# A change to a kernel

A Trainium2 kernel in Tile for eight cores. Each change is traced through the code before it is run; then its result is given, and at the end why.

## The inputs

From the reference program:

~~~python
kernel_name = 'mk_seq_postln_d1_jaxref_r4_ce4fcf'
_drawn_inputs = setup_float32
def setup_float32(seed: int=0):
    np.random.seed(seed)
    _w = jnp.asarray
    def _L0_attn_setup():
        import jax, jax.numpy as jnp
        import numpy as np
        B, N, D = (2, 512, 256)
        H, FD, HD = (16, 16, 64)
        ENC = 128
        EPS = 1e-12
        RD = 4.0
        RRD = 2.0
        R2 = float(np.sqrt(2.0))
        def taylor_exp(x):
            x2 = (x[..., :, None] * x[..., None, :]).reshape(*x.shape[:-1], FD * FD) / R2
            return jnp.concatenate([jnp.ones_like(x[..., :1]), x / RRD, x2 / RD], axis=-1)
        key = jax.random.key(0)
        ks = jax.random.split(key, 7)
        s = 1.0 / np.sqrt(D)
        x = jax.random.normal(ks[0], (B, N, D), dtype=jnp.float32)
        Wq = jax.random.normal(ks[1], (H * FD, D), dtype=jnp.float32) * s
        Wk = jax.random.normal(ks[2], (H * FD, D), dtype=jnp.float32) * s
        Wv = jax.random.normal(ks[3], (H * HD, D), dtype=jnp.float32) * s
        Wk_enc = jax.random.normal(ks[4], (H * FD, D), dtype=jnp.float32) * s
        Wv_enc = jax.random.normal(ks[5], (H * HD, D), dtype=jnp.float32) * s
        Wout = jax.random.normal(ks[6], (D, H * HD), dtype=jnp.float32) * s
        return {'x': x, 'Wq': Wq, 'Wk': Wk, 'Wv': Wv, 'Wk_enc': Wk_enc, 'Wv_enc': Wv_enc, 'Wout': Wout}
    _L0_attn_in = _L0_attn_setup()
    def _L0_ffn_setup():
        import jax, jax.numpy as jnp
        import numpy as np
        E, H, I = (8, 256, 1024)
        B, S = (4, 512)
        key = jax.random.key(0)
        k0, k1, k2, k3 = jax.random.split(key, 4)
        s = 0.02
        return {'hidden_states': jax.random.normal(k0, (B, S, H), dtype=jnp.float32), 'w1': jax.random.normal(k1, (E, H, I), dtype=jnp.float32) * s, 'b1': jnp.zeros((E, I), dtype=jnp.float32), 'w2': jax.random.normal(k2, (E, I, H), dtype=jnp.float32) * s, 'b2': jnp.zeros((E, H), dtype=jnp.float32), 'wr': jax.random.normal(k3, (H, E), dtype=jnp.float32) * s, 'br': jnp.zeros((E,), dtype=jnp.float32)}
    _L0_ffn_in = _L0_ffn_setup()
    _d = {'L0_attn_x': _L0_attn_in['x'], 'L0_attn_Wq': _L0_attn_in['Wq'], 'L0_attn_Wk': _L0_attn_in['Wk'], 'L0_attn_Wv': _L0_attn_in['Wv'], 'L0_attn_Wk_enc': _L0_attn_in['Wk_enc'], 'L0_attn_Wv_enc': _L0_attn_in['Wv_enc'], 'L0_attn_Wout': _L0_attn_in['Wout'], 'L0_ffn_w1': _L0_ffn_in['w1'], 'L0_ffn_b1': _L0_ffn_in['b1'], 'L0_ffn_w2': _L0_ffn_in['w2'], 'L0_ffn_b2': _L0_ffn_in['b2'], 'L0_ffn_wr': _L0_ffn_in['wr'], 'L0_ffn_br': _L0_ffn_in['br']}
    _x0 = _d['L0_attn_x']
    _d['L0_attn_x'] = jax.random.normal(jax.random.fold_in(jax.random.key(0), 1), (8, 512, 256), dtype=_x0.dtype)
    del _x0
    return _d
def setup_float32(seed=0):
    import zlib
    import numpy as np
    out = dict(_drawn_inputs(seed))
    spreads = {'L0_ffn_b1': (0.0, 0.409), 'L0_ffn_b2': (0.0, 0.1), 'L0_ffn_br': (0.0, 0.1)}
    factors = {}
    for name, (base, spread) in spreads.items():
        noise = np.random.default_rng([zlib.crc32(name.encode()), seed]).standard_normal(out[name].shape)
        drawn = base * np.exp(spread * noise) if base else spread * noise
        out[name] = jnp.asarray(drawn.astype(out[name].dtype))
    for name, factor in factors.items():
        out[name] = (out[name] * factor).astype(out[name].dtype)
    return out
def setup_inputs():
    return {k: jnp.asarray(v).astype(jnp.bfloat16) for k, v in setup_float32(0).items()}
~~~

## The kernel

This version passes the check below.

~~~python
from collections import deque
import concourse.bass as bass
from concourse import mybir
from concourse.masks import make_identity
from concourse.replica_groups import PhysicalAddress, get_dma_mask_from_physical, logical_to_physical_core_id
DT = mybir.dt
AF = mybir.ActivationFunctionType
ALU = mybir.AluOpType
BF = DT.bfloat16
F32 = DT.float32
AX = mybir.AxisListType
P = 128
NT = 4
D = 256
H = 16
HD = 64
E = 8
I = 1024
def input_shard_spec():
    return {"L0_attn_x": (("core_a", "core_b", "hbm"), None, None)}
def kernel(tc, ins, outs):
    nc = tc.nc
    out = outs[0]
    from contextlib import ExitStack
    with ExitStack() as st:
        cp = st.enter_context(tc.tile_pool(name="const", bufs=1))
        wk = st.enter_context(tc.tile_pool(name="work", bufs=2))
        ps = st.enter_context(tc.tile_pool(name="psum", bufs=2, space=bass.MemoryType.PSUM))
        body(tc, nc, ins, out, cp, wk, ps)
def body(tc, nc, ins, out, cp, wk, ps):
    V, S, G, T = nc.vector, nc.scalar, nc.gpsimd, nc.tensor
    x_d = ins["L0_attn_x"]
    g = lambda n: ins["L0_" + n][:]
    def ct(shape, dt, name):
        return cp.tile(shape, dt, name=name)
    uid = [0]
    def psS(dt=F32, shape=None):
        uid[0] += 1
        return ps.tile(shape or [P, 1024], dt, name=f"S{uid[0]}", tag="S", bufs=2)
    def psY(dt=F32, shape=None):
        uid[0] += 1
        return ps.tile(shape or [P, 512], dt, name=f"Y{uid[0]}", tag="Y", bufs=3)
    def psM(dt=F32, shape=None):
        uid[0] += 1
        return ps.tile(shape or [P, 512], dt, name=f"M{uid[0]}", tag="M", bufs=1)
    warm = ct([P, 512], BF, "warm")
    wsc = ct([P, 8], F32, "wsc")
    def keep_warm(n, w=512):
        p_ = psY()
        for _ in range(n):
            T.matmul(p_[:, 0:w], lhsT=warm[:, 0:P], rhs=warm[:, 0:w], start=True, stop=True, skip_group_check=True)
    hm = ct([P, 8], F32, "hm")
    V.memset(hm[:], 1.0)
    G.affine_select(hm[:], hm[:], pattern=[[-16, 8]], compare_op=ALU.is_ge, fill=0.0, base=0, channel_multiplier=1)
    G.affine_select(hm[:], hm[:], pattern=[[16, 8]], compare_op=ALU.is_ge, fill=0.0, base=15, channel_multiplier=-1)
    ident = ct([P, P], BF, "ident")
    make_identity(nc, ident[:])
    ones = ct([P, 512], BF, "ones")
    V.memset(ones[:], 1.0)
    tri = ct([P, P], BF, "tri")
    G.affine_select(tri[:], ones[:, 0:P], pattern=[[1, P]], compare_op=ALU.is_ge, fill=0.0, base=0, channel_multiplier=-1)
    tris = ct([P, P], BF, "tris")
    G.affine_select(tris[:], ones[:, 0:P], pattern=[[1, P]], compare_op=ALU.is_ge, fill=0.0, base=-1, channel_multiplier=-1)
    mhalf = ct([P, 1], F32, "mhalf")
    V.memset(mhalf[:], -0.5)
    iota_h = ct([P, 512], DT.float16, "iota_h")
    G.iota(iota_h[:], pattern=[[1, 512]], base=1, channel_multiplier=0, allow_small_or_imprecise_dtypes=True)
    iota8 = ct([P, E], F32, "iota8")
    V.tensor_scalar(iota8[:], iota_h[:, 0:E], -1.0, None, ALU.add)
    cyc = [0]
    def evac(dst, src):
        cyc[0] += 1
        if cyc[0] % 2:
            V.tensor_copy(dst, src)
        else:
            S.copy(dst, src)
    V.memset(warm[:], 0.0)
    S.activation(wsc[:], warm[:, 0:8], AF.Gelu)
    xT = ct([P, 2, 512], BF, "xT")
    wqT = ct([P, 2, D], BF, "wqT")
    wkT = ct([P, 2, D], BF, "wkT")
    wkeT = ct([P, 2, D], BF, "wkeT")
    wvT = ct([P, 2, 1024], BF, "wvT")
    wveT = ct([P, 2, 1024], BF, "wveT")
    WO = ct([P, 8, 272], BF, "WO")
    for d_, s_ in ((xT, x_d[0]), (wqT, g("attn_Wq")), (wkT, g("attn_Wk")), (wkeT, g("attn_Wk_enc")),
                   (wveT, g("attn_Wv_enc")), (wvT, g("attn_Wv")), (WO[:, :, 0:256], g("attn_Wout"))):
        nc.sync.dma_start_transpose(out=d_[:, :, :], in_=s_)
    wo = ct([P, 2, 1024], BF, "wo")
    nc.sync.dma_start(out=wo[:], in_=g("attn_Wout").rearrange("(t p) d -> p t d", p=P))
    w1 = [ct([P, 2, I], BF, f"w1_{e}") for e in range(E)]
    w2 = [ct([P, 8, D], BF, f"w2_{e}") for e in range(E)]
    for e in range(E):
        nc.sync.dma_start(out=w1[e][:], in_=g("ffn_w1")[e].rearrange("(k p) i -> p k i", p=P))
        nc.sync.dma_start(out=w2[e][:], in_=g("ffn_w2")[e].rearrange("(k p) d -> p k d", p=P))
    wr = ct([P, 2, E], BF, "wr")
    nc.scalar.dma_start(out=wr[:], in_=g("ffn_wr").rearrange("(t p) e -> p t e", p=P))
    br_p = ct([P, E], BF, "br_p")
    G.memset(br_p[:], 0.0)
    nc.scalar.dma_start(out=br_p[0:1, :], in_=g("ffn_br").rearrange("(o e) -> o e", o=1))
    b1_p = ct([P, I], BF, "b1_p")
    G.memset(b1_p[:], 0.0)
    nc.scalar.dma_start(out=b1_p[0:E, :], in_=g("ffn_b1"))
    b2_r = ct([P, E, D], BF, "b2_r")
    G.memset(b2_r[:], 0.0)
    nc.scalar.dma_start(out=b2_r[0:1, :, :], in_=g("ffn_b2").rearrange("(o e) d -> o e d", o=1))
    keep_warm(7)
    qf = ct([P, 2, 512], BF, "qf")
    kT = ct([P, 2, 512], BF, "kT")
    keT = ct([P, 2, P], BF, "keT")
    qm = [wk.tile([P, 8, 512], BF, name=f"qm{t}", tag="big") for t in range(2)]
    for t in range(2):
        for w_, d_, n_ in ((wqT, qf, 512), (wkeT, keT, P), (wkT, kT, 512)):
            p_ = psY()
            for dk in range(2):
                T.matmul(p_[:, 0:n_], lhsT=w_[:, dk, t * P:(t + 1) * P], rhs=xT[:, dk, 0:n_], start=dk == 0, stop=dk == 1)
            evac(d_[:, t, :], p_[:, 0:n_])
        for h in range(8):
            V.tensor_scalar(qm[t][:, h, :], qf[:, t, :], hm[:, h:h + 1], None, ALU.mult)
    vt = [ct([P, H, 65], BF, f"v{m}") for m in range(5)]
    vc = [vt[0]] + [ct([P, H, 65], BF, f"vc{m}") for m in range(1, 4)]
    for m in range(5):
        G.memset(vt[m][:, :, 64:65], 1.0)
        p_ = psS()
        w_ = wveT if m == 0 else wvT
        tt = 0 if m == 0 else m - 1
        for hf in range(2):
            for dk in range(2):
                T.matmul(p_[:, hf * 512:(hf + 1) * 512], lhsT=xT[:, dk, tt * P:(tt + 1) * P],
                         rhs=w_[:, dk, hf * 512:(hf + 1) * 512], start=dk == 0, stop=dk == 1)
        evac(vt[m][:, :, 0:64], p_[:].rearrange("p (h e) -> p h e", e=64))
        if 1 <= m <= 3:
            G.tensor_tensor(vc[m][:], vc[m - 1][:], vt[m][:], ALU.add)
    every = ct([P, 8, NT, D], BF, "every")
    G.memset(every[:], 0.0)
    IW = ct([P, 2, 264], BF, "IW")
    lc = ct([P, 2, E], F32, "lc")
    def wout_prep():
        p_ = psM()
        for k in range(8):
            for dk in range(2):
                T.matmul(p_[:, k * E:(k + 1) * E], lhsT=wo[:, dk, k * P:(k + 1) * P], rhs=wr[:, dk, :], start=dk == 0, stop=dk == 1)
        for dk in range(2):
            T.matmul(p_[:, 64:72], lhsT=ones[:, 0:P], rhs=wr[:, dk, :], start=dk == 0, stop=dk == 1)
        T.matmul(p_[:, 72:80], lhsT=ones[:, 0:P], rhs=br_p[:], start=True, stop=True)
        V.tensor_copy(WO[:, :, 256:264], p_[:, 0:64].rearrange("p (k e) -> p k e", e=E))
        V.tensor_copy(lc[:], p_[:, 64:80].rearrange("p (k e) -> p k e", e=E))
        G.memset(IW[:], 0.0)
        for dk in range(2):
            G.tensor_copy(IW[:, dk, dk * P:(dk + 1) * P], ident[:])
            G.tensor_copy(IW[:, dk, 256:264], wr[:, dk, :])
    b1T = ct([P, 8, E], F32, "b1T")
    def b1_prep():
        p_ = psM()
        for m in range(8):
            T.matmul(p_[:, m * E:(m + 1) * E], lhsT=b1_p[:, m * P:(m + 1) * P], rhs=ident[:, 0:E], start=True, stop=True)
        V.tensor_copy(b1T[:], p_[:, 0:64].rearrange("p (k e) -> p k e", e=E))
    ADD1 = (0, 1)
    yn = [wk.tile([P, 1024], BF, name=f"yn{j}", tag="yn", bufs=2) for j in range(NT)]
    x1 = ct([P, NT, D], F32, "x1")
    x1b = ct([P, NT, D], BF, "x1b")
    oh = ct([P, NT, 2, E], BF, "oh")
    gate = ct([P, NT], F32, "gate")
    dl = ct([P, NT], F32, "dl")
    ORDER = (1, 2, 3, 0)
    fill = deque()
    Atiles = {}
    def do_fill(budget):
        while fill and budget > 0:
            c_, f_ = fill.popleft()
            f_()
            budget -= c_
    def score_unit(j, t, m):
        s_ = psS()
        k_ = keT[:, t, :] if m == 0 else kT[:, t, (m - 1) * P:m * P]
        for q_ in range(2):
            T.matmul(s_[:, q_ * 512:(q_ + 1) * 512], lhsT=k_, rhs=qm[t][:, 4 * q_:4 * q_ + 4, j * P:(j + 1) * P],
                     start=True, stop=True)
        uid[0] += 1
        a_ = wk.tile([P, 8, P], BF, name=f"A{uid[0]}", tag="A", bufs=12)
        S.activation(a_[:], s_[:].rearrange("p (h n) -> p h n", n=P), AF.Square, bias=1.0, scale=0.25)
        if j in ADD1:
            V.tensor_scalar(a_[:], a_[:], 1.0, None, ALU.add)
        if m == j + 1:
            G.affine_select(a_[:], a_[:], pattern=[[0, 8], [1, P]], compare_op=ALU.is_ge, fill=0.0, base=0, channel_multiplier=-1)
        Atiles[(j, t, m)] = a_
    def av_group(j, t, half):
        y_ = psY()
        yv = y_[:, 0:260].rearrange("p (h e) -> p h e", e=65)
        h0 = t * 8 + half * 4
        def consts():
            T.matmul(y_[:, 0:260], lhsT=ones[:, 0:P], rhs=vc[j][:, h0:h0 + 4, :], start=True, stop=False, skip_group_check=True)
            T.matmul(y_[:, 0:260], lhsT=tri[:], rhs=vt[j + 1][:, h0:h0 + 4, :], start=False, stop=False, skip_group_check=True)
        if j not in ADD1:
            fill.append((230, consts))
        def head(i_):
            def f():
                for m in range(j + 2):
                    T.matmul(yv[:, i_, :], lhsT=Atiles[(j, t, m)][:, half * 4 + i_, :], rhs=vt[m][:, h0 + i_, :],
                             start=j in ADD1 and m == 0, stop=m == j + 1, skip_group_check=True)
            return f
        for i_ in range(4):
            fill.append((30 * (j + 2), head(i_)))
        def norm():
            z_ = wk.tile([P, 4], F32, name=f"z{j}_{t}_{half}", tag="z", bufs=4)
            V.tensor_scalar(z_[:], yv[:, :, 64], 2e-12, None, ALU.add)
            V.reciprocal(z_[:], z_[:])
            V.tensor_tensor(yn[j][:, h0 * 64:(h0 + 4) * 64].rearrange("p (h e) -> p h e", e=64), yv[:, :, 0:64],
                            z_[:].unsqueeze(2).broadcast_to([P, 4, 64]), ALU.mult)
        fill.append((0, norm))
    def post(j):
        yT = wk.tile([P, 8, P], BF, name=f"yT{j}", tag="yT", bufs=2)
        def tr():
            t_ = psM(BF, [P, 1024])
            for k in range(8):
                T.transpose(t_[:, k * P:(k + 1) * P], yn[j][:, k * P:(k + 1) * P], ident[:])
            V.tensor_copy(yT[:], t_[:].rearrange("p (a b) -> p a b", b=P))
        fill.append((450, tr))
        def proj():
            r_ = psM()
            for dk in range(2):
                T.matmul(r_[:, 0:264], lhsT=xT[:, dk, j * P:(j + 1) * P], rhs=IW[:, dk, :], start=dk == 0, stop=False)
            for k in range(8):
                T.matmul(r_[:, 0:264], lhsT=yT[:, k, :], rhs=WO[:, k, 0:264], start=False, stop=k == 7)
            st_ = wk.tile([P, 6], F32, name=f"st{j}", tag="st", bufs=2)
            mv = wk.tile([P, 2], F32, name=f"mv{j}", tag="mv", bufs=2)
            rs = wk.tile([P, 1], F32, name=f"rs{j}", tag="rs", bufs=2)
            V.bn_stats(st_[:], r_[:, 0:256])
            V.bn_aggr(mv[:], st_[:])
            V.tensor_scalar(rs[:], mv[:, 1:2], 1e-5, None, ALU.add)
            G.tensor_tensor(rs[:], rs[:], mhalf[:], ALU.pow)
            lg = wk.tile([P, E], F32, name=f"lg{j}", tag="lg", bufs=2)
            l2 = wk.tile([P, E], F32, name=f"l2{j}", tag="l2", bufs=2)
            V.tensor_scalar(l2[:], lc[:, 0, :], mv[:, 0:1], None, ALU.mult)
            V.tensor_tensor(lg[:], r_[:, 256:264], l2[:], ALU.subtract)
            V.scalar_tensor_tensor(lg[:], lg[:], rs[:, 0:1], lc[:, 1, :], ALU.mult, ALU.add)
            mx = wk.tile([P, 8], F32, name=f"mx{j}", tag="mx", bufs=2)
            mi = wk.tile([P, 8], DT.uint32, name=f"mi{j}", tag="mi", bufs=2)
            ef = wk.tile([P, 1], F32, name=f"ef{j}", tag="ef", bufs=2)
            V.max(mx[:], lg[:])
            V.max_index(mi[:], mx[:], lg[:])
            V.tensor_copy(ef[:], mi[:, 0:1])
            V.tensor_scalar(oh[:, j, 0, :], iota8[:], ef[:, 0:1], None, ALU.is_equal)
            V.tensor_scalar(oh[:, j, 1, :], iota8[:], ef[:, 0:1], None, ALU.is_gt)
            V.tensor_scalar(x1b[:, j, :], r_[:, 0:256], mv[:, 0:1], rs[:, 0:1], ALU.subtract, ALU.mult)
            V.tensor_scalar(x1[:, j, :], r_[:, 0:256], mv[:, 0:1], rs[:, 0:1], ALU.subtract, ALU.mult)
            V.tensor_tensor(dl[:, j:j + 1], mx[:, 0:1], mx[:, 1:2], ALU.subtract)
        fill.append((1100, proj))
    for j in ORDER:
        for t in range(2):
            for m in range(j + 2):
                score_unit(j, t, m)
                do_fill(500)
            for half in range(2):
                av_group(j, t, half)
        post(j)
        if j == 1:
            wout_prep()
            b1_prep()
    do_fill(1e9)
    keep_warm(8)
    rk = psY()
    cn = psM()
    z32 = warm[:, 0:32]
    T.matmul(rk[:, 0:32], lhsT=ones[:, 0:P], rhs=z32, start=True, stop=False, skip_group_check=True)
    for jj in range(NT):
        j = ORDER[jj]
        T.matmul(cn[:, 0:16], lhsT=ones[:, 0:P], rhs=oh[:, j, :, :], start=jj == 0, stop=jj == NT - 1)
        T.matmul(rk[:, j * E:(j + 1) * E], lhsT=tris[:], rhs=oh[:, j, 0, :], start=False, stop=False, skip_group_check=True)
        for k in range(jj + 1, NT):
            T.matmul(rk[:, ORDER[k] * E:(ORDER[k] + 1) * E], lhsT=ones[:, 0:P], rhs=oh[:, j, 0, :], start=False,
                     stop=jj == NT - 1, skip_group_check=True)
    meta = ct([1, 16], DT.int32, "meta")
    cnf = ct([P, 8], F32, "cnf")
    val = ct([P, NT, E], F32, "val")
    V.tensor_scalar(meta[:, 0:8], cn[0:1, 0:8], 1.0, None, ALU.max)
    V.scalar_tensor_tensor(val[:], rk[:, 0:32].rearrange("p (j e) -> p j e", e=E), 1.0, oh[:, :, 0, :], ALU.add, ALU.mult)
    V.tensor_copy(meta[:, 8:16], cn[0:1, 8:16])
    V.tensor_copy(cnf[:], cn[:, 8:16])
    def setup(eng, specs):
        r = [eng.alloc_register(f"cnt{i_}_{str(eng.engine)[-4:]}") for i_ in range(E)]
        eng.load(r, meta[0:1, 0:E])
        c = [eng.snap(x_, min_val=1, max_val=512) for x_ in r]
        regs = [eng.alloc_register(f"cst{i_}_{str(eng.engine)[-4:]}") for i_ in range(3)]
        for r_, v_ in zip(regs, (1, 512, 2)):
            eng.reg_mov(r_, v_)
        one, w_, two = (eng.snap(r_, min_val=v_, max_val=v_) for r_, v_ in zip(regs, (1, 512, 2)))
        out_ = []
        for si, second in enumerate(specs):
            d2 = (w_, two) if second else (one, one)
            sh = [eng.shape_register(si * E + e) for e in range(E)]
            for h_ in range(2):
                eng.move_shape(sh[4 * h_:4 * h_ + 4], [[(one, c[4 * h_ + e]), d2, (one, one), (one, one)] for e in range(4)])
            out_.append(sh)
        return out_
    (sh_pe,) = setup(T, [False])
    sh_v1, sh_v2 = setup(V, [False, True])
    (sh_a,) = setup(S, [False])
    ro = [V.alloc_register(f"off{i_}") for i_ in range(E)]
    V.load(ro, meta[0:1, E:2 * E])
    o_dve = [V.snap(x_, min_val=0, max_val=512) for x_ in ro]
    def at(shape, name):
        return wk.tile(shape, BF, name=name, tag="A", bufs=12)
    keep_warm(4)
    xes, hts = {}, {}
    pt2 = [at([P, 2, 512], f"PT{s}") for s in range(2)]
    PT = [pt2[s // 2][:, s % 2] for s in range(NT)]
    ysT = ct([P, 2, 1024], BF, "ysT")
    yes = [at([P, 2, 512], f"ye{i_}") for i_ in range(2)]
    pm2 = [at([P, 2, 512], f"Pm{j}") for j in range(2)]
    Pm = [pm2[j // 2][:, j % 2] for j in range(NT)]
    for y_ in yes:
        G.memset(y_[:], 0.0)
    sl8 = ct([P, NT, E], F32, "sl8")
    slot = ct([P, NT], F32, "slot")
    gt = ct([P, NT], F32, "gt")
    def disp(e):
        pe_ = wk.tile([P, NT, 512], BF, name=f"pe{e}", tag="pe", bufs=2)
        s_ = psS(F32, [P, 2, 512])
        for j in range(NT):
            V.tensor_scalar(pe_[:, j, :].shape_from_register(sh_v1[e]), iota_h[:].shape_from_register(sh_v1[e]),
                            val[:, j, e:e + 1], None, ALU.is_equal)
        for k in range(2):
            for j in range(NT):
                T.matmul(s_[:, k, :].shape_from_register(sh_pe[e]), lhsT=x1b[:, j, k * P:(k + 1) * P],
                         rhs=pe_[:, j, :].shape_from_register(sh_pe[e]), start=j == 0, stop=j == NT - 1)
        xe = wk.tile([P, 2, 512], BF, name=f"xe{e}", tag="xe", bufs=2)
        V.tensor_copy(xe[:].shape_from_register(sh_v2[e]), s_[:].shape_from_register(sh_v2[e]))
        xes[e] = xe
    def up(e):
        ht = wk.tile([P, 8, 512], BF, name=f"ht{e}", tag="big", bufs=2)
        hts[e] = ht
        for mp in range(4):
            s_ = psS(F32, [P, 2, 512])
            for mm in range(2):
                m = mp * 2 + mm
                o_ = s_[:, mm, :]
                for k in range(2):
                    T.matmul(o_.shape_from_register(sh_pe[e]), lhsT=w1[e][:, k, m * P:(m + 1) * P],
                             rhs=xes[e][:, k, :].shape_from_register(sh_pe[e]), start=k == 0, stop=k == 1)
                S.activation(ht[:, m, :].shape_from_register(sh_a[e]), o_.shape_from_register(sh_a[e]), AF.Gelu,
                             bias=b1T[:, m, e:e + 1])
    def down(e):
        ye = yes[e % 2]
        for m2 in range(2):
            p_ = psY()
            o_ = p_[:].shape_from_register(sh_pe[e])
            T.matmul(o_, lhsT=b2_r[:, e, m2 * P:(m2 + 1) * P], rhs=ones[:].shape_from_register(sh_pe[e]), start=True, stop=False)
            for k in range(8):
                T.matmul(o_, lhsT=w2[e][:, k, m2 * P:(m2 + 1) * P], rhs=hts[e][:, k, :].shape_from_register(sh_pe[e]),
                         start=False, stop=k == 7)
            V.tensor_copy(ye[:, m2, :].shape_from_register(sh_v1[e]), p_[:].shape_from_register(sh_v1[e]))
        V.tensor_copy(ysT[:, :, bass.ds(o_dve[e], 512)], ye[:])
    def slots():
        V.tensor_tensor(sl8[:], oh[:, :, 0, :], cnf[:].unsqueeze(1).broadcast_to([P, NT, E]), ALU.mult)
        V.tensor_tensor(sl8[:], sl8[:], val[:], ALU.add)
        V.tensor_reduce(slot[:], sl8[:], AX.X, ALU.add)
        for j in range(NT):
            V.tensor_scalar(Pm[j], iota_h[:], slot[:, j:j + 1], None, ALU.is_equal)
        S.activation(gt[:], dl[:], AF.Tanh, scale=0.5)
        V.tensor_scalar(gate[:], gt[:], 0.5, 0.5, ALU.mult, ALU.add)
    def pt_build(s):
        t_ = psM(BF, [P, 1024])
        for j in range(NT):
            T.transpose(t_[:, j * P:(j + 1) * P], Pm[j][:, s * P:(s + 1) * P], ident[:])
        V.tensor_copy(PT[s], t_[:, 0:512])
    disp(0)
    for e in range(E):
        up(e)
        if e + 1 < E:
            disp(e + 1)
        if e == 1:
            slots()
        if 2 <= e < 2 + NT:
            pt_build(e - 2)
        if e:
            down(e - 1)
    down(E - 1)
    ys = at([P, NT, D], "ys")
    for s in range(NT):
        t_ = psY(BF, [P, 1024])
        for dk in range(2):
            T.transpose(t_[:, dk * P:(dk + 1) * P], ysT[:, dk, s * P:(s + 1) * P], ident[:])
        V.tensor_copy(ys[:, s, :], t_[:, 0:256])
    mine = at([P, NT, D], "mine")
    for j in range(NT):
        p_ = psY()
        for s in range(NT):
            T.matmul(p_[:, 0:256], lhsT=PT[s][:, j * P:(j + 1) * P], rhs=ys[:, s, :], start=s == 0, stop=s == NT - 1)
        x2 = wk.tile([P, D], F32, name=f"x2{j}", tag="x2", bufs=2)
        V.scalar_tensor_tensor(x2[:], p_[:, 0:256], gate[:, j:j + 1], x1[:, j, :], ALU.mult, ALU.add)
        st_ = wk.tile([P, 6], F32, name=f"st2{j}", tag="st", bufs=2)
        mv = wk.tile([P, 2], F32, name=f"mv2{j}", tag="mv", bufs=2)
        rs = wk.tile([P, 1], F32, name=f"rs2{j}", tag="rs", bufs=2)
        V.bn_stats(st_[:], x2[:])
        V.bn_aggr(mv[:], st_[:])
        V.tensor_scalar(rs[:], mv[:, 1:2], 1e-5, None, ALU.add)
        G.tensor_tensor(rs[:], rs[:], mhalf[:], ALU.pow)
        V.tensor_scalar(mine[:, j, :], x2[:], mv[:, 0:1], rs[:, 0:1], ALU.subtract, ALU.mult)
    gather(tc, nc, out, mine, every)
def gather(tc, nc, out, mine, every):
    def engines(src, dst):
        mask = get_dma_mask_from_physical(src, dst)
        return mask, bin(mask).count("1")
    with tc.collective(replica_groups=[list(range(8))], shared_outs=[every[:]], sems=NT) as cc:
        for arm in tc.SwitchCoreId([mybir.EngineType.Pool]):
            rank = arm.logical % 8
            base = arm.logical - rank
            phys = [logical_to_physical_core_id(base + r, arm.node_id_4) for r in range(8)]
            root = PhysicalAddress.from_phys(phys[0], node_id=arm.node_id_4)
            if not rank:
                cc.wait_entry_barrier(synchronizes=[])
            for j in range(NT):
                if rank:
                    cc.remote_dma(every[:, rank, j, :], mine[:, j, :], remote_sem=cc.sems[j], pid=root.pnc,
                                  routing_id=root.rid, dma_engine_mask=engines(phys[rank], phys[0])[0])
                else:
                    cc.wait_inc(cc.sems[j], sum(engines(phys[r], phys[0])[1] for r in range(1, 8)),
                                acquire=[every[:, 1:8, j, :]])
    for j in range(NT):
        nc.scalar.dma_start(out=out[0, j * P:(j + 1) * P, :], in_=mine[:, j, :])
        nc.sync.dma_start(out=out[1:8, j * P:(j + 1) * P, :].rearrange("r p d -> p r d"), in_=every[:, 1:8, j, :])
~~~

## The check

Each version is built for the chip and then run in the instruction-level simulator with its race detector on. The run must end, and the outputs must be finite and agree with the reference within bounds. A version can fail by a data race, a semaphore race, a deadlock, NaN or inf, wrong values, a read of memory that it has not written, or a refusal by the build. The simulator fills memory that was never written with NaN and refuses most reads of bytes that still belong to an earlier tile. Tile gives a tile its slot at its first write; tiles of one tag take their slots in the order in which the code first writes them, while other ready work may be reordered; a deadlock over slots is found when the kernel is built. The race detector takes semaphore waits and drains, with what follows from them, as order. Queue order serves between TensorE's matmuls and transposes, except in the row-tile case below; on another engine it does not order a compute instruction's write after an earlier compute instruction's read, whatever the distance. It also counts as data races, when nothing orders them, two engines on one PSUM bank and 32-partition quadrant, reads included; two matmuls from different row tiles of one tiling mode into one bank and quadrant; and two Pool instructions in which different Q7 cores both read or both write the same 16 partitions, the cores being counted from each operand's start partition. A wait on an engine's compute instruction covers its earlier compute instructions. Most reads of SBUF or PSUM bytes last written under another tensor's name are refused, padding included.

## Change 1, to the kernel above

~~~diff
--- before.py
+++ after.py
@@ -25,9 +25,14 @@
     with ExitStack() as st:
         cp = st.enter_context(tc.tile_pool(name="const", bufs=1))
         wk = st.enter_context(tc.tile_pool(name="work", bufs=2))
-        ps = st.enter_context(tc.tile_pool(name="psum", bufs=2, space=bass.MemoryType.PSUM))
-        body(tc, nc, ins, out, cp, wk, ps)
-def body(tc, nc, ins, out, cp, wk, ps):
+        body(tc, nc, ins, out, cp, wk)
+def body(tc, nc, ins, out, cp, wk):
+    with tc.manual_schedule(engines={mybir.EngineType.PE, mybir.EngineType.Activation, mybir.EngineType.DVE}):
+        with tc.tile_pool(name="psum", bufs=1, space=bass.MemoryType.PSUM) as ps:
+            ctx = attention(tc, nc, ins, cp, wk, ps)
+        with tc.tile_pool(name="psum2", bufs=1, space=bass.MemoryType.PSUM) as ps:
+            ffn(tc, nc, out, cp, wk, ps, **ctx)
+def attention(tc, nc, ins, cp, wk, ps):
     V, S, G, T = nc.vector, nc.scalar, nc.gpsimd, nc.tensor
     x_d = ins["L0_attn_x"]
     g = lambda n: ins["L0_" + n][:]
@@ -49,6 +54,7 @@
         p_ = psY()
         for _ in range(n):
             T.matmul(p_[:, 0:w], lhsT=warm[:, 0:P], rhs=warm[:, 0:w], start=True, stop=True, skip_group_check=True)
+    V.memset(warm[:], 0.0)
     hm = ct([P, 8], F32, "hm")
     V.memset(hm[:], 1.0)
     G.affine_select(hm[:], hm[:], pattern=[[-16, 8]], compare_op=ALU.is_ge, fill=0.0, base=0, channel_multiplier=1)
@@ -57,8 +63,6 @@
     make_identity(nc, ident[:])
     ones = ct([P, 512], BF, "ones")
     V.memset(ones[:], 1.0)
-    tri = ct([P, P], BF, "tri")
-    G.affine_select(tri[:], ones[:, 0:P], pattern=[[1, P]], compare_op=ALU.is_ge, fill=0.0, base=0, channel_multiplier=-1)
     tris = ct([P, P], BF, "tris")
     G.affine_select(tris[:], ones[:, 0:P], pattern=[[1, P]], compare_op=ALU.is_ge, fill=0.0, base=-1, channel_multiplier=-1)
     mhalf = ct([P, 1], F32, "mhalf")
@@ -66,15 +70,6 @@
     iota_h = ct([P, 512], DT.float16, "iota_h")
     G.iota(iota_h[:], pattern=[[1, 512]], base=1, channel_multiplier=0, allow_small_or_imprecise_dtypes=True)
     iota8 = ct([P, E], F32, "iota8")
-    V.tensor_scalar(iota8[:], iota_h[:, 0:E], -1.0, None, ALU.add)
-    cyc = [0]
-    def evac(dst, src):
-        cyc[0] += 1
-        if cyc[0] % 2:
-            V.tensor_copy(dst, src)
-        else:
-            S.copy(dst, src)
-    V.memset(warm[:], 0.0)
     S.activation(wsc[:], warm[:, 0:8], AF.Gelu)
     xT = ct([P, 2, 512], BF, "xT")
     wqT = ct([P, 2, D], BF, "wqT")
@@ -109,28 +104,35 @@
     kT = ct([P, 2, 512], BF, "kT")
     keT = ct([P, 2, P], BF, "keT")
     qm = [wk.tile([P, 8, 512], BF, name=f"qm{t}", tag="big") for t in range(2)]
-    for t in range(2):
-        for w_, d_, n_ in ((wqT, qf, 512), (wkeT, keT, P), (wkT, kT, 512)):
-            p_ = psY()
-            for dk in range(2):
-                T.matmul(p_[:, 0:n_], lhsT=w_[:, dk, t * P:(t + 1) * P], rhs=xT[:, dk, 0:n_], start=dk == 0, stop=dk == 1)
-            evac(d_[:, t, :], p_[:, 0:n_])
+    def proj_qk(w_, t, n_):
+        p_ = psY()
+        for dk in range(2):
+            T.matmul(p_[:, 0:n_], lhsT=w_[:, dk, t * P:(t + 1) * P], rhs=xT[:, dk, 0:n_], start=dk == 0, stop=dk == 1)
+        return p_[:, 0:n_]
+    def mask_q(t):
         for h in range(8):
             V.tensor_scalar(qm[t][:, h, :], qf[:, t, :], hm[:, h:h + 1], None, ALU.mult)
+    qp = [proj_qk(wqT, t, 512) for t in range(2)]
+    V.tensor_copy(qf[:, 0, :], qp[0])
+    S.copy(qf[:, 1, :], qp[1])
+    mask_q(0)
+    for t in range(2):
+        S.copy(kT[:, t, :], proj_qk(wkT, t, 512))
+    for t in range(2):
+        S.copy(keT[:, t, :], proj_qk(wkeT, t, P))
+    V.tensor_scalar(iota8[:], iota_h[:, 0:E], -1.0, None, ALU.add)
     vt = [ct([P, H, 65], BF, f"v{m}") for m in range(5)]
-    vc = [vt[0]] + [ct([P, H, 65], BF, f"vc{m}") for m in range(1, 4)]
     for m in range(5):
         G.memset(vt[m][:, :, 64:65], 1.0)
-        p_ = psS()
-        w_ = wveT if m == 0 else wvT
-        tt = 0 if m == 0 else m - 1
-        for hf in range(2):
+    def v_half(m, hf):
+        def f():
+            p_ = psY()
+            w_, tt = (wveT, 0) if m == 0 else (wvT, m - 1)
             for dk in range(2):
-                T.matmul(p_[:, hf * 512:(hf + 1) * 512], lhsT=xT[:, dk, tt * P:(tt + 1) * P],
-                         rhs=w_[:, dk, hf * 512:(hf + 1) * 512], start=dk == 0, stop=dk == 1)
-        evac(vt[m][:, :, 0:64], p_[:].rearrange("p (h e) -> p h e", e=64))
-        if 1 <= m <= 3:
-            G.tensor_tensor(vc[m][:], vc[m - 1][:], vt[m][:], ALU.add)
+                T.matmul(p_[:], lhsT=xT[:, dk, tt * P:(tt + 1) * P], rhs=w_[:, dk, hf * 512:(hf + 1) * 512],
+                         start=dk == 0, stop=dk == 1)
+            S.copy(vt[m][:, 8 * hf:8 * hf + 8, 0:64], p_[:].rearrange("p (h e) -> p h e", e=64))
+        return f
     every = ct([P, 8, NT, D], BF, "every")
     G.memset(every[:], 0.0)
     IW = ct([P, 2, 264], BF, "IW")
@@ -145,17 +147,16 @@
         T.matmul(p_[:, 72:80], lhsT=ones[:, 0:P], rhs=br_p[:], start=True, stop=True)
         V.tensor_copy(WO[:, :, 256:264], p_[:, 0:64].rearrange("p (k e) -> p k e", e=E))
         V.tensor_copy(lc[:], p_[:, 64:80].rearrange("p (k e) -> p k e", e=E))
-        G.memset(IW[:], 0.0)
-        for dk in range(2):
-            G.tensor_copy(IW[:, dk, dk * P:(dk + 1) * P], ident[:])
-            G.tensor_copy(IW[:, dk, 256:264], wr[:, dk, :])
+    G.memset(IW[:], 0.0)
+    for dk in range(2):
+        G.tensor_copy(IW[:, dk, dk * P:(dk + 1) * P], ident[:])
+        G.tensor_copy(IW[:, dk, 256:264], wr[:, dk, :])
     b1T = ct([P, 8, E], F32, "b1T")
     def b1_prep():
         p_ = psM()
         for m in range(8):
             T.matmul(p_[:, m * E:(m + 1) * E], lhsT=b1_p[:, m * P:(m + 1) * P], rhs=ident[:, 0:E], start=True, stop=True)
         V.tensor_copy(b1T[:], p_[:, 0:64].rearrange("p (k e) -> p k e", e=E))
-    ADD1 = (0, 1)
     yn = [wk.tile([P, 1024], BF, name=f"yn{j}", tag="yn", bufs=2) for j in range(NT)]
     x1 = ct([P, NT, D], F32, "x1")
     x1b = ct([P, NT, D], BF, "x1b")
@@ -164,11 +165,13 @@
     dl = ct([P, NT], F32, "dl")
     ORDER = (1, 2, 3, 0)
     fill = deque()
-    Atiles = {}
+    Atiles, R, last = {}, {}, []
+    NA = 14
     def do_fill(budget):
         while fill and budget > 0:
             c_, f_ = fill.popleft()
-            f_()
+            if f_ is not None:
+                f_()
             budget -= c_
     def score_unit(j, t, m):
         s_ = psS()
@@ -177,10 +180,9 @@
             T.matmul(s_[:, q_ * 512:(q_ + 1) * 512], lhsT=k_, rhs=qm[t][:, 4 * q_:4 * q_ + 4, j * P:(j + 1) * P],
                      start=True, stop=True)
         uid[0] += 1
-        a_ = wk.tile([P, 8, P], BF, name=f"A{uid[0]}", tag="A", bufs=12)
+        a_ = wk.tile([P, 8, P], BF, name=f"A{uid[0]}", tag="A", bufs=NA)
         S.activation(a_[:], s_[:].rearrange("p (h n) -> p h n", n=P), AF.Square, bias=1.0, scale=0.25)
-        if j in ADD1:
-            V.tensor_scalar(a_[:], a_[:], 1.0, None, ALU.add)
+        V.tensor_scalar(a_[:], a_[:], 1.0, None, ALU.add)
         if m == j + 1:
             G.affine_select(a_[:], a_[:], pattern=[[0, 8], [1, P]], compare_op=ALU.is_ge, fill=0.0, base=0, channel_multiplier=-1)
         Atiles[(j, t, m)] = a_
@@ -188,16 +190,11 @@
         y_ = psY()
         yv = y_[:, 0:260].rearrange("p (h e) -> p h e", e=65)
         h0 = t * 8 + half * 4
-        def consts():
-            T.matmul(y_[:, 0:260], lhsT=ones[:, 0:P], rhs=vc[j][:, h0:h0 + 4, :], start=True, stop=False, skip_group_check=True)
-            T.matmul(y_[:, 0:260], lhsT=tri[:], rhs=vt[j + 1][:, h0:h0 + 4, :], start=False, stop=False, skip_group_check=True)
-        if j not in ADD1:
-            fill.append((230, consts))
         def head(i_):
             def f():
                 for m in range(j + 2):
                     T.matmul(yv[:, i_, :], lhsT=Atiles[(j, t, m)][:, half * 4 + i_, :], rhs=vt[m][:, h0 + i_, :],
-                             start=j in ADD1 and m == 0, stop=m == j + 1, skip_group_check=True)
+                             start=m == 0, stop=m == j + 1, skip_group_check=True)
             return f
         for i_ in range(4):
             fill.append((30 * (j + 2), head(i_)))
@@ -214,7 +211,7 @@
             t_ = psM(BF, [P, 1024])
             for k in range(8):
                 T.transpose(t_[:, k * P:(k + 1) * P], yn[j][:, k * P:(k + 1) * P], ident[:])
-            V.tensor_copy(yT[:], t_[:].rearrange("p (a b) -> p a b", b=P))
+            S.copy(yT[:], t_[:].rearrange("p (a b) -> p a b", b=P))
         fill.append((450, tr))
         def proj():
             r_ = psM()
@@ -233,76 +230,114 @@
             l2 = wk.tile([P, E], F32, name=f"l2{j}", tag="l2", bufs=2)
             V.tensor_scalar(l2[:], lc[:, 0, :], mv[:, 0:1], None, ALU.mult)
             V.tensor_tensor(lg[:], r_[:, 256:264], l2[:], ALU.subtract)
-            V.scalar_tensor_tensor(lg[:], lg[:], rs[:, 0:1], lc[:, 1, :], ALU.mult, ALU.add)
+            R[j] = (r_, mv, rs, lg)
+        fill.append((1350, proj))
+        def route():
+            r_, mv, rs, lg = R[j]
+            nm = wk.tile([P, 1], F32, name=f"nm{j}", tag="nm", bufs=2)
             mx = wk.tile([P, 8], F32, name=f"mx{j}", tag="mx", bufs=2)
             mi = wk.tile([P, 8], DT.uint32, name=f"mi{j}", tag="mi", bufs=2)
             ef = wk.tile([P, 1], F32, name=f"ef{j}", tag="ef", bufs=2)
+            V.scalar_tensor_tensor(lg[:], lg[:], rs[:, 0:1], lc[:, 1, :], ALU.mult, ALU.add)
+            V.scalar_tensor_tensor(nm[:], mv[:, 0:1], -1.0, rs[:], ALU.mult, ALU.mult)
             V.max(mx[:], lg[:])
             V.max_index(mi[:], mx[:], lg[:])
             V.tensor_copy(ef[:], mi[:, 0:1])
             V.tensor_scalar(oh[:, j, 0, :], iota8[:], ef[:, 0:1], None, ALU.is_equal)
             V.tensor_scalar(oh[:, j, 1, :], iota8[:], ef[:, 0:1], None, ALU.is_gt)
-            V.tensor_scalar(x1b[:, j, :], r_[:, 0:256], mv[:, 0:1], rs[:, 0:1], ALU.subtract, ALU.mult)
+            S.activation(x1b[:, j, :], r_[:, 0:256], AF.Identity, scale=rs[:, 0:1], bias=nm[:, 0:1])
+            V.tensor_tensor(dl[:, j:j + 1], mx[:, 0:1], mx[:, 1:2], ALU.subtract)
+        def late():
+            r_, mv, rs, lg = R[j]
             V.tensor_scalar(x1[:, j, :], r_[:, 0:256], mv[:, 0:1], rs[:, 0:1], ALU.subtract, ALU.mult)
-            V.tensor_tensor(dl[:, j:j + 1], mx[:, 0:1], mx[:, 1:2], ALU.subtract)
-        fill.append((1100, proj))
+        if j != ORDER[-1]:
+            fill.append((600, None))
+        fill.append((0, route))
+        if j != ORDER[-1]:
+            fill.append((0, late))
+        else:
+            last.append(late)
+    for m, hf in ((0, 0), (1, 0), (2, 0), (0, 1), (1, 1), (2, 1)):
+        fill.append((530, v_half(m, hf)))
+    first = True
     for j in ORDER:
         for t in range(2):
-            for m in range(j + 2):
+            for m in [*range(1, j + 2), 0]:
                 score_unit(j, t, m)
-                do_fill(500)
+                if first:
+                    first = False
+                    mask_q(1)
+                do_fill(800)
             for half in range(2):
                 av_group(j, t, half)
+            if j == ORDER[0] and t == 0:
+                fill.append((300, wout_prep))
+                fill.append((300, b1_prep))
+            if j == ORDER[0]:
+                for hf in range(2):
+                    fill.append((530, v_half(3 + t, hf)))
         post(j)
-        if j == 1:
-            wout_prep()
-            b1_prep()
     do_fill(1e9)
     keep_warm(8)
     rk = psY()
-    cn = psM()
-    z32 = warm[:, 0:32]
-    T.matmul(rk[:, 0:32], lhsT=ones[:, 0:P], rhs=z32, start=True, stop=False, skip_group_check=True)
+    cn = psY()
+    T.matmul(rk[:, 0:32], lhsT=ones[:, 0:P], rhs=warm[:, 0:32], start=True, stop=False, skip_group_check=True)
     for jj in range(NT):
         j = ORDER[jj]
-        T.matmul(cn[:, 0:16], lhsT=ones[:, 0:P], rhs=oh[:, j, :, :], start=jj == 0, stop=jj == NT - 1)
-        T.matmul(rk[:, j * E:(j + 1) * E], lhsT=tris[:], rhs=oh[:, j, 0, :], start=False, stop=False, skip_group_check=True)
         for k in range(jj + 1, NT):
             T.matmul(rk[:, ORDER[k] * E:(ORDER[k] + 1) * E], lhsT=ones[:, 0:P], rhs=oh[:, j, 0, :], start=False,
-                     stop=jj == NT - 1, skip_group_check=True)
+                     stop=False, skip_group_check=True)
+        T.matmul(cn[:, 0:16], lhsT=ones[:, 0:P], rhs=oh[:, j, :, :], start=jj == 0, stop=jj == NT - 1)
+        T.matmul(rk[:, j * E:(j + 1) * E], lhsT=tris[:], rhs=oh[:, j, 0, :], start=False, stop=jj == NT - 1,
+                 skip_group_check=True)
     meta = ct([1, 16], DT.int32, "meta")
     cnf = ct([P, 8], F32, "cnf")
     val = ct([P, NT, E], F32, "val")
     V.tensor_scalar(meta[:, 0:8], cn[0:1, 0:8], 1.0, None, ALU.max)
+    V.tensor_copy(meta[:, 8:16], cn[0:1, 8:16])
     V.scalar_tensor_tensor(val[:], rk[:, 0:32].rearrange("p (j e) -> p j e", e=E), 1.0, oh[:, :, 0, :], ALU.add, ALU.mult)
-    V.tensor_copy(meta[:, 8:16], cn[0:1, 8:16])
     V.tensor_copy(cnf[:], cn[:, 8:16])
-    def setup(eng, specs):
-        r = [eng.alloc_register(f"cnt{i_}_{str(eng.engine)[-4:]}") for i_ in range(E)]
+    return dict(x1=x1, x1b=x1b, oh=oh, gate=gate, dl=dl, val=val, cnf=cnf, meta=meta, late=last[0], iota_h=iota_h,
+                ident=ident, ones=ones, warm=warm, w1=w1, w2=w2, b1T=b1T, b2_r=b2_r, mhalf=mhalf, every=every, NA=NA)
+def ffn(tc, nc, out, cp, wk, ps, x1, x1b, oh, gate, dl, val, cnf, meta, late, iota_h, ident, ones, warm, w1, w2, b1T,
+        b2_r, mhalf, every, NA):
+    V, S, G, T = nc.vector, nc.scalar, nc.gpsimd, nc.tensor
+    uid = [0]
+    def ct(shape, dt, name):
+        return cp.tile(shape, dt, name=name)
+    def psU(dt=F32, shape=None):
+        uid[0] += 1
+        return ps.tile(shape or [P, 512], dt, name=f"U{uid[0]}", tag="U", bufs=4)
+    def psX():
+        uid[0] += 1
+        return ps.tile([P, 2, 512], F32, name=f"X{uid[0]}", tag="X", bufs=1)
+    def psD(dt=F32, shape=None):
+        uid[0] += 1
+        return ps.tile(shape or [P, 512], dt, name=f"D{uid[0]}", tag="D", bufs=2)
+    def counts(eng):
+        key = str(eng.engine)[-4:].replace(".", "_")
+        cs = [eng.alloc_register(f"cs{i_}_{key}") for i_ in range(3)]
+        for r_, v_ in zip(cs, (1, 512, 2)):
+            eng.reg_mov(r_, v_)
+        r = [eng.alloc_register(f"cnt{i_}_{key}") for i_ in range(E)]
         eng.load(r, meta[0:1, 0:E])
-        c = [eng.snap(x_, min_val=1, max_val=512) for x_ in r]
-        regs = [eng.alloc_register(f"cst{i_}_{str(eng.engine)[-4:]}") for i_ in range(3)]
-        for r_, v_ in zip(regs, (1, 512, 2)):
-            eng.reg_mov(r_, v_)
-        one, w_, two = (eng.snap(r_, min_val=v_, max_val=v_) for r_, v_ in zip(regs, (1, 512, 2)))
-        out_ = []
-        for si, second in enumerate(specs):
-            d2 = (w_, two) if second else (one, one)
-            sh = [eng.shape_register(si * E + e) for e in range(E)]
-            for h_ in range(2):
-                eng.move_shape(sh[4 * h_:4 * h_ + 4], [[(one, c[4 * h_ + e]), d2, (one, one), (one, one)] for e in range(4)])
-            out_.append(sh)
-        return out_
-    (sh_pe,) = setup(T, [False])
-    sh_v1, sh_v2 = setup(V, [False, True])
-    (sh_a,) = setup(S, [False])
-    ro = [V.alloc_register(f"off{i_}") for i_ in range(E)]
-    V.load(ro, meta[0:1, E:2 * E])
-    o_dve = [V.snap(x_, min_val=0, max_val=512) for x_ in ro]
+        return cs, r
+    def shapes(eng, cs, r, base, pair):
+        one, w_, two = cs
+        d2 = (w_, two) if pair else (one, one)
+        sh = [eng.shape_register(base + e) for e in range(E)]
+        for h_ in range(2):
+            eng.move_shape(sh[4 * h_:4 * h_ + 4], [[(one, r[4 * h_ + e]), d2, (one, one), (one, one)] for e in range(4)])
+        return sh
+    cs_v, r_v = counts(V)
+    sh_v1 = shapes(V, cs_v, r_v, 0, False)
+    cs_p, r_p = counts(T)
+    sh_pe = shapes(T, cs_p, r_p, 0, False)
+    cs_a, r_a = counts(S)
+    sh_a = shapes(S, cs_a, r_a, 0, False)
     def at(shape, name):
-        return wk.tile(shape, BF, name=name, tag="A", bufs=12)
-    keep_warm(4)
-    xes, hts = {}, {}
+        return wk.tile(shape, BF, name=name, tag="A", bufs=NA)
+    xes, hts, pes = {}, {}, {}
     pt2 = [at([P, 2, 512], f"PT{s}") for s in range(2)]
     PT = [pt2[s // 2][:, s % 2] for s in range(NT)]
     ysT = ct([P, 2, 1024], BF, "ysT")
@@ -314,36 +349,36 @@
     sl8 = ct([P, NT, E], F32, "sl8")
     slot = ct([P, NT], F32, "slot")
     gt = ct([P, NT], F32, "gt")
-    def disp(e):
+    def pbuild(e):
         pe_ = wk.tile([P, NT, 512], BF, name=f"pe{e}", tag="pe", bufs=2)
-        s_ = psS(F32, [P, 2, 512])
         for j in range(NT):
             V.tensor_scalar(pe_[:, j, :].shape_from_register(sh_v1[e]), iota_h[:].shape_from_register(sh_v1[e]),
                             val[:, j, e:e + 1], None, ALU.is_equal)
+        pes[e] = pe_
+    def disp(e):
+        s_ = psX()
         for k in range(2):
             for j in range(NT):
                 T.matmul(s_[:, k, :].shape_from_register(sh_pe[e]), lhsT=x1b[:, j, k * P:(k + 1) * P],
-                         rhs=pe_[:, j, :].shape_from_register(sh_pe[e]), start=j == 0, stop=j == NT - 1)
+                         rhs=pes[e][:, j, :].shape_from_register(sh_pe[e]), start=j == 0, stop=j == NT - 1)
         xe = wk.tile([P, 2, 512], BF, name=f"xe{e}", tag="xe", bufs=2)
         V.tensor_copy(xe[:].shape_from_register(sh_v2[e]), s_[:].shape_from_register(sh_v2[e]))
         xes[e] = xe
-    def up(e):
-        ht = wk.tile([P, 8, 512], BF, name=f"ht{e}", tag="big", bufs=2)
-        hts[e] = ht
-        for mp in range(4):
-            s_ = psS(F32, [P, 2, 512])
-            for mm in range(2):
-                m = mp * 2 + mm
-                o_ = s_[:, mm, :]
-                for k in range(2):
-                    T.matmul(o_.shape_from_register(sh_pe[e]), lhsT=w1[e][:, k, m * P:(m + 1) * P],
-                             rhs=xes[e][:, k, :].shape_from_register(sh_pe[e]), start=k == 0, stop=k == 1)
-                S.activation(ht[:, m, :].shape_from_register(sh_a[e]), o_.shape_from_register(sh_a[e]), AF.Gelu,
-                             bias=b1T[:, m, e:e + 1])
+    def up(e, ms):
+        if e not in hts:
+            hts[e] = wk.tile([P, 8, 512], BF, name=f"ht{e}", tag="big", bufs=2)
+        for m in ms:
+            s_ = psU()
+            o_ = s_[:]
+            for k in range(2):
+                T.matmul(o_.shape_from_register(sh_pe[e]), lhsT=w1[e][:, k, m * P:(m + 1) * P],
+                         rhs=xes[e][:, k, :].shape_from_register(sh_pe[e]), start=k == 0, stop=k == 1)
+            S.activation(hts[e][:, m, :].shape_from_register(sh_a[e]), o_.shape_from_register(sh_a[e]), AF.Gelu,
+                         bias=b1T[:, m, e:e + 1])
     def down(e):
         ye = yes[e % 2]
         for m2 in range(2):
-            p_ = psY()
+            p_ = psD()
             o_ = p_[:].shape_from_register(sh_pe[e])
             T.matmul(o_, lhsT=b2_r[:, e, m2 * P:(m2 + 1) * P], rhs=ones[:].shape_from_register(sh_pe[e]), start=True, stop=False)
             for k in range(8):
@@ -360,16 +395,26 @@
         S.activation(gt[:], dl[:], AF.Tanh, scale=0.5)
         V.tensor_scalar(gate[:], gt[:], 0.5, 0.5, ALU.mult, ALU.add)
     def pt_build(s):
-        t_ = psM(BF, [P, 1024])
+        t_ = psD(BF, [P, 1024])
         for j in range(NT):
             T.transpose(t_[:, j * P:(j + 1) * P], Pm[j][:, s * P:(s + 1) * P], ident[:])
         V.tensor_copy(PT[s], t_[:, 0:512])
+    pbuild(0)
+    sh_v2 = shapes(V, cs_v, r_v, E, True)
     disp(0)
+    pbuild(1)
+    ro = [V.alloc_register(f"off{i_}") for i_ in range(E)]
+    V.load(ro, meta[0:1, E:2 * E])
+    o_dve = [V.snap(x_, min_val=0, max_val=512) for x_ in ro]
     for e in range(E):
-        up(e)
+        up(e, range(0, 4))
         if e + 1 < E:
             disp(e + 1)
-        if e == 1:
+        up(e, range(4, 8))
+        if e + 2 < E:
+            pbuild(e + 2)
+        if e == 0:
+            late()
             slots()
         if 2 <= e < 2 + NT:
             pt_build(e - 2)
@@ -377,26 +422,37 @@
             down(e - 1)
     down(E - 1)
     ys = at([P, NT, D], "ys")
-    for s in range(NT):
-        t_ = psY(BF, [P, 1024])
-        for dk in range(2):
-            T.transpose(t_[:, dk * P:(dk + 1) * P], ysT[:, dk, s * P:(s + 1) * P], ident[:])
-        V.tensor_copy(ys[:, s, :], t_[:, 0:256])
-    mine = at([P, NT, D], "mine")
+    for h_ in range(2):
+        t_ = psD(BF, [P, 1024])
+        for s in range(2):
+            for dk in range(2):
+                T.transpose(t_[:, s * 256 + dk * P:s * 256 + (dk + 1) * P], ysT[:, dk, (2 * h_ + s) * P:(2 * h_ + s + 1) * P], ident[:])
+        (V.tensor_copy if h_ == 0 else S.copy)(ys[:, 2 * h_:2 * h_ + 2, :], t_[:, 0:512].rearrange("p (s d) -> p s d", d=D))
+    mine = [at([P, D], f"mine{j}") for j in range(NT)]
+    pst = []
     for j in range(NT):
-        p_ = psY()
+        p_ = psU()
         for s in range(NT):
             T.matmul(p_[:, 0:256], lhsT=PT[s][:, j * P:(j + 1) * P], rhs=ys[:, s, :], start=s == 0, stop=s == NT - 1)
-        x2 = wk.tile([P, D], F32, name=f"x2{j}", tag="x2", bufs=2)
-        V.scalar_tensor_tensor(x2[:], p_[:, 0:256], gate[:, j:j + 1], x1[:, j, :], ALU.mult, ALU.add)
+        pst.append(p_)
+    x2s, mvs, rss = {}, {}, {}
+    def ln_a(j):
+        x2 = x2s[j] = wk.tile([P, D], F32, name=f"x2{j}", tag="x2", bufs=2)
         st_ = wk.tile([P, 6], F32, name=f"st2{j}", tag="st", bufs=2)
-        mv = wk.tile([P, 2], F32, name=f"mv2{j}", tag="mv", bufs=2)
-        rs = wk.tile([P, 1], F32, name=f"rs2{j}", tag="rs", bufs=2)
+        mv = mvs[j] = wk.tile([P, 2], F32, name=f"mv2{j}", tag="mv", bufs=2)
+        rs = rss[j] = wk.tile([P, 1], F32, name=f"rs2{j}", tag="rs", bufs=2)
+        V.scalar_tensor_tensor(x2[:], pst[j][:, 0:256], gate[:, j:j + 1], x1[:, j, :], ALU.mult, ALU.add)
         V.bn_stats(st_[:], x2[:])
         V.bn_aggr(mv[:], st_[:])
         V.tensor_scalar(rs[:], mv[:, 1:2], 1e-5, None, ALU.add)
         G.tensor_tensor(rs[:], rs[:], mhalf[:], ALU.pow)
-        V.tensor_scalar(mine[:, j, :], x2[:], mv[:, 0:1], rs[:, 0:1], ALU.subtract, ALU.mult)
+    def ln_b(j):
+        V.tensor_scalar(mine[j][:], x2s[j][:], mvs[j][:, 0:1], rss[j][:, 0:1], ALU.subtract, ALU.mult)
+    ln_a(0)
+    for j in range(1, NT):
+        ln_a(j)
+        ln_b(j - 1)
+    ln_b(NT - 1)
     gather(tc, nc, out, mine, every)
 def gather(tc, nc, out, mine, every):
     def engines(src, dst):
@@ -412,11 +468,11 @@
                 cc.wait_entry_barrier(synchronizes=[])
             for j in range(NT):
                 if rank:
-                    cc.remote_dma(every[:, rank, j, :], mine[:, j, :], remote_sem=cc.sems[j], pid=root.pnc,
+                    cc.remote_dma(every[:, rank, j, :], mine[j][:], remote_sem=cc.sems[j], pid=root.pnc,
                                   routing_id=root.rid, dma_engine_mask=engines(phys[rank], phys[0])[0])
                 else:
                     cc.wait_inc(cc.sems[j], sum(engines(phys[r], phys[0])[1] for r in range(1, 8)),
                                 acquire=[every[:, 1:8, j, :]])
     for j in range(NT):
-        nc.scalar.dma_start(out=out[0, j * P:(j + 1) * P, :], in_=mine[:, j, :])
+        nc.scalar.dma_start(out=out[0, j * P:(j + 1) * P, :], in_=mine[j][:])
         nc.sync.dma_start(out=out[1:8, j * P:(j + 1) * P, :].rearrange("r p d -> p r d"), in_=every[:, 1:8, j, :])
~~~

### Trace

1. Hunks in order.
   - The kernel splits into `attention` and `ffn` under `manual_schedule` for PE, ACT and DVE, with two successive PSUM pools.
   - `warm` is zeroed earlier; `tri`, `vc`, `evac`, `consts` and `ADD1` go.
   - Q/K projections are reordered through tag Y. V becomes `v_half` fill items, also on Y.
   - `IW` is filled at setup; NA goes 12 to 14; order m becomes 1..j+1, 0.
   - `proj` splits into `proj`, `route` and `late`; the last `late` moves into `ffn`.
   - `cn` moves from M to Y.
   - Shapes are built from raw registers. FFN tags are U(4), X(1), D(2).
   - `mine` becomes four tiles. The tail gets `ln_a`/`ln_b`.

2. PSUM space. The first pool has S 2×2 banks + Y 3 + M 1 = 8. The second has U 4×1 + X 1×2 + D 2×1 = 8. Both fit exactly.

3. Start of the program. `V.memset(warm[:], 0.0)` precedes `keep_warm(7)` and the Gelu warm-up. `qp` holds two Y tiles; the warm tile is the third and has no later reader. `qf[:, 0]` is written by V and `qf[:, 1]` by S. `mask_q(0)` precedes the first score. `mask_q(1)` comes after `score_unit(1,0,1)`, which reads only `qm[0]`. `kT` and `keT` are both complete before it. `iota8` is written before any `route`.

4. Is every V half written before a head reads it?
   - Fill starts with six items of 530. Each `do_fill(800)` takes two (800-530=270, then -260). Three units at j=1, t=0 emit m = 0, 1, 2, both halves.
   - The heads of (1,0) are queued after that, then `wout_prep`, `b1_prep`, `v_half(3,0)`, `v_half(3,1)`.
   - At t=1, unit one emits 4×90, norm, 4×90, norm, leaving 80, then `wout_prep`. Unit two emits `b1_prep` and `v_half(3,0)`; unit three emits `v_half(3,1)`.
   - `vt[4]` is queued before `post(1)` and emitted in j=2's first two units. j=2 heads need `vt[0..3]`, j=3 heads need `vt[4]`. All are written by then. The ones column comes from the setup memset.

5. Attention arithmetic. Blocks j=2,3 used `consts` to add the +1 terms; now all do `V.tensor_scalar(a_[:], a_[:], 1.0, ...)` before `affine_select` zeroes the future keys. The sum is the same. A head's `start=m == 0` clears the bank's bits, but earlier heads are finished and their data stays, so four heads may follow one another. `Atiles` for m=0 is written last, yet heads are emitted only after all units of that t.

6. Tag A. j=1 makes 6 tiles, j=2 makes 8, j=3 makes 10. The six of j=1 are consumed by j=2's first fill. For (2,1), the heads are emitted in j=3's first two units. At most about one and a half groups of 4 or 5 are live, against 14. No unit waits for a head that PE meets later.

7. Tag M has one slot, held from `proj` until `late`. Is another M tile written between?
   - After `post(1)`: `tr` in j=2's second unit, `proj` in the third, None, `route` and `late` in the fourth. Both preps are earlier.
   - For j=2: `tr` and `proj` in j=3's second unit, `late` in the third.
   - For j=3: `proj` in j=0's second unit; at t=1 `late(3)` comes before `tr(0)` in the queue.
   - For j=0 the slot stays occupied into `ffn`. `cn = psY()` avoids it, so nothing in `attention` waits there.

8. Does ACT race with DVE on `r_`'s bank? `route` reads it by `S.activation`, `late` by V. Tile serializes same-bank pairs of two engines, so a wait is placed. `x*rs + (-mean*rs)` equals the old form, with `nm` written first. Identity with [P,1] scale and bias is legal.

9. The last `late` reads `r_` of the first pool after it closed and after `psum2` tiles were written. Which bank?
   - First-use order in pool one is Y, S, M: banks 0-2, 3-6, 7 if tags are laid out in that order. In pool two it is X, U, D: 0-1, 2-5, 6-7.
   - Before `late()` at e=0 only X (`disp(0)`, `disp(1)`) and U (`up(0)`) are written. D's first write is `down(0)` at e=1, after `late`. So the M bank meets D only, whose write is traced later.
   - If instead the whole second pool waited for the last release of the first, X would wait for `late`, while DVE's `xe` copy stands before it: a cycle. Releases depend on a tile's accessors, and are per tile. The code for pool closing is not printed. This remains the chief risk, between C-free order and D.

10. rk/cn. The first matmul on `rk` starts it over 0:32; later ones add. `cn` starts at jj=0 and stops at jj=3. At jj=3 the k loop is empty, and the `tris` matmul carries the stop. They have different tiles, hence different banks. `meta`, `val`, `cnf` follow.

11. Registers. `move_shape` now gets the loaded registers without `snap`. A value from a raw register goes stale only when the register is rewritten, and `cs` and `r` are written once each. Names differ per engine. `sh_v2` is built before `disp(0)` uses it, and `o_dve` before `down(0)`. Whether `move_shape` takes raw registers is not shown.

12. FFN order.
   - PE: disp 0, up 0 lower, disp 1, up 0 upper; then up 1, disp 2, up 1, down 0.
   - `disp(e+1)` needs `pe(e+1)`, built one iteration before, and X, freed by the `xe(e)` copy. `pbuild(e+2)` reuses the slot of `pe(e)`, already read by `disp(e)`.
   - `xe(e+1)` replaces `xe(e-1)`, done on PE. `ht(e)` replaces `ht(e-2)`, whose `down` ended iteration e-1.
   - At e=7 there is neither disp nor pbuild; `down(6)`, then `down(7)`. No cycle.
   - `slots` runs at e=0, before `pt_build(0)` at e=2.

13. Tail. Tag A needs PT 2, yes 2, Pm 2, ys 1, mine 4 = 11 of 14. `pst` needs four U, exactly 4. x2, mv and rs have 2 each: `ln_a(2)` follows `ln_b(0)`. The pow runs on Pool over SBUF only. The gather reads `mine[j][:]` with the same semaphores and counts. The transposes fill 512 bf16 columns of a 2 KiB bank.

14. SBUF: three `vc` of 2080 B and `tri` go; two A slots of 2048 B and small tiles come. It shrinks.

15. Weighing. The riskiest new access is `late()`'s read of `r_` past the pool's end. It is closed by D's first write standing after `late()` and by X and U being placed away from M's bank. Should closing be handled pool-wide, the build would find a deadlock. All else traced is consistent. A pass is forecast, with that reserve.

Verdict before the run: it passes the check (chance of passing: 70 in 100).

### Result

The version deadlocked.

~~~text
concourse.bass_interp.DeadlockException: Deadlock detected!
Core 0, ins I-1041, BassTilePoolBoundary (release boundary of pool psum) from kernel.py::31 deadlocked waiting for instruction I-1164, InstTensorScalarPtr from kernel.py::252 to complete in instruction I-1041
Core 0, ins I-1042, BassTilePoolBoundary (alloc boundary of pool psum2) from kernel.py::33 deadlocked waiting for instruction I-1041, BassTilePoolBoundary (release boundary of pool psum) from kernel.py::31 to complete in instruction I-1042
Core 0, ins I-1083, InstMatmult from kernel.py::362 deadlocked waiting for instruction I-1042, BassTilePoolBoundary (alloc boundary of pool psum2) from kernel.py::33 to complete in instruction I-1083
Core 0, ins I-1084, InstMatmult from kernel.py::362 deadlocked waiting for instruction I-1042, BassTilePoolBoundary (alloc boundary of pool psum2) from kernel.py::33 to complete in instruction I-1084
Core 0, ins I-1084, InstMatmult from kernel.py::362 deadlocked waiting for instruction I-1083, InstMatmult from kernel.py::362 to start in instruction I-1084
Core 0, ins I-1085, InstMatmult from kernel.py::362 deadlocked waiting for instruction I-1084, InstMatmult from kernel.py::362 to start in instruction I-1085
Core 0, ins I-1086, InstMatmult from kernel.py::362 deadlocked waiting for instructio
~~~

## Trying a fix

Step 9 foresaw it: release I-1041 waits for I-1164, a tensor-scalar matching `late`, hence I-1042 and matmuls I-1083/I-1084 wait; DVE's `xe` copy precedes `late()`. The message is cut. Here the last `late` is moved ahead of pool closing; calling it after `cnf` keeps routing first.

~~~diff
--- before.py
+++ after.py
@@ -298,7 +298,8 @@
     V.scalar_tensor_tensor(val[:], rk[:, 0:32].rearrange("p (j e) -> p j e", e=E), 1.0, oh[:, :, 0, :], ALU.add, ALU.mult)
     V.tensor_copy(cnf[:], cn[:, 8:16])
-    return dict(x1=x1, x1b=x1b, oh=oh, gate=gate, dl=dl, val=val, cnf=cnf, meta=meta, late=last[0], iota_h=iota_h,
+    last[0]()
+    return dict(x1=x1, x1b=x1b, oh=oh, gate=gate, dl=dl, val=val, cnf=cnf, meta=meta, iota_h=iota_h,
                 ident=ident, ones=ones, warm=warm, w1=w1, w2=w2, b1T=b1T, b2_r=b2_r, mhalf=mhalf, every=every, NA=NA)
-def ffn(tc, nc, out, cp, wk, ps, x1, x1b, oh, gate, dl, val, cnf, meta, late, iota_h, ident, ones, warm, w1, w2, b1T,
+def ffn(tc, nc, out, cp, wk, ps, x1, x1b, oh, gate, dl, val, cnf, meta, iota_h, ident, ones, warm, w1, w2, b1T,
         b2_r, mhalf, every, NA):
     V, S, G, T = nc.vector, nc.scalar, nc.gpsimd, nc.tensor
@@ -415,5 +416,4 @@
             pbuild(e + 2)
         if e == 0:
-            late()
             slots()
         if 2 <= e < 2 + NT:
~~~

The last reader of `r_` now stands in `attention`, needs only values already produced, and precedes every wait of DVE on a `psum2` matmul, so both boundaries can complete. No tile, slot or byte is added; `mv` and `rs` are released earlier. No other first-pool tile is used in `ffn`. What remains is a second fault in the FFN that the deadlock hid, such as the raw registers given to `move_shape`; the traced orders there show no cycle. Chance of passing: 85 in 100.

The patched version passed the check.

The run confirms that moving the last `late` ahead of the pool's end lets the check finish. The raw registers given to `move_shape` passed in the same run. The patched version was not run on a chip. The patch cures the fault. It gives up running that DVE read beside the first FFN work: the `psum2` matmuls now wait for it. By the same reasoning, queueing `late` in `fill` for every j should also serve; that was not run.

## Why change 1 failed

The message shows the deciding edges: the alloc boundary of `psum2` waits for the release boundary of `psum`, which waits for the last `late`. So the space passes on as a whole, once the accessors of the closed pool's tiles are done. The message is cut before it says what `late` waits for. The code gives that edge: on DVE, in the order fixed by `manual_schedule`, `late` stands behind the `xe` copy, which reads what the `psum2` matmuls write. Before the change one pool served the whole kernel, so there was no hand-over, and `proj` wrote `x1` in the same fill item that filled `r_`. The order of DVE was not fixed by `manual_schedule` either.

On a chip. The build stops while the instructions are being ordered, so no program exists and nothing reaches a chip.

The trace in hindsight. Step 9 stated the right cycle, then set it aside on an assumed bank layout and on releases being "per tile". No layout is printed, and nothing printed says that closing a pool goes tile by tile. The per-tile release concerns slots inside one pool; here a whole pool is closed while a reader is still to come, and a second pool that also fills all 8 banks is opened. Two facts were printed: the two `with tc.tile_pool(...)` blocks for PSUM stand in sequence, and `late()` follows `disp(0)` and `disp(1)` in `ffn` under `manual_schedule`. Any pool-wide hand-over then deadlocks, and step 15 should have weighed that above a guessed placement.

Step 9's phrase "between C-free order and D" means nothing. Step 12's "No cycle" left out the edge from `psum`. Step 7's "nothing in `attention` waits there" is right but misses the wait in `ffn`. The patched version passed with `late` run before the first pool closes.

To carry over. When a change splits one pool into two opened in turn under a fixed engine order, list every access to the first pool's tiles traced after its `with` block ends, and check that none stands, on its engine, behind an instruction that needs the second pool, directly or through what it waits for.
